# A change to a kernel

A Trainium2 kernel in raw Bass. Each change is traced through the code before it is run; then its result is given, and at the end why.

## The inputs

From the reference program:

~~~python
kernel_name = 'mk_hybrid_d2_jaxref_r8_0ae5a7'
~~~

The reference program's inputs, by name, type and shape:

~~~text
L0_attn_a_x: float32 [1, 2048, 128]
L0_attn_a_W_in: float32 [512, 128]
L0_attn_a_conv_w: float32 [256, 1, 4]
L0_attn_a_conv_b: float32 [256]
L0_attn_a_W_B: float32 [64, 256]
L0_attn_a_W_C: float32 [256, 64]
L0_attn_a_D_param: float32 [256]
L0_attn_a_W_out: float32 [128, 256]
L0_attn_a_ln_gamma: float32 [128]
L0_attn_a_ln_beta: float32 [128]
L0_attn_b_Wq: float32 [128, 128]
L0_attn_b_bq: float32 [128]
L0_attn_b_Wk: float32 [128, 128]
L0_attn_b_bk: float32 [128]
L0_attn_b_Wv: float32 [128, 128]
L0_attn_b_bv: float32 [128]
L0_attn_b_Wo: float32 [128, 128]
L0_attn_b_bo: float32 [128]
L0_attn_b_W1: float32 [128, 512]
L0_attn_b_b1: float32 [512]
L0_attn_b_W2: float32 [512, 128]
L0_attn_b_b2: float32 [128]
L0_attn_b_ln1_w: float32 [128]
L0_attn_b_ln1_b: float32 [128]
L0_attn_b_ln2_w: float32 [128]
L0_attn_b_ln2_b: float32 [128]
L0_ffn_Wr: float32 [128, 9]
L0_ffn_Wg: float32 [9, 128, 352]
L0_ffn_Wu: float32 [9, 128, 352]
L0_ffn_Wd: float32 [9, 352, 128]
L1_attn_a_Wq: float32 [128, 128]
L1_attn_a_Wk: float32 [128, 128]
L1_attn_a_Wv: float32 [128, 128]
L1_attn_a_Wo: float32 [128, 128]
L1_attn_b_bind_key: float32 [128]
L1_attn_b_unbind_key: float32 [128]
L1_attn_b_gate: float32 [1]
L1_attn_b_decay: float32 []
L1_ffn_norm1_w: float32 [128]
L1_ffn_norm2_w: float32 [128]
L1_ffn_wq: float32 [128, 128]
L1_ffn_wk: float32 [128, 128]
L1_ffn_wv: float32 [128, 128]
L1_ffn_wo: float32 [128, 128]
L1_ffn_router_w: float32 [128, 8]
L1_ffn_sh_gate: float32 [128, 256]
L1_ffn_sh_up: float32 [128, 256]
L1_ffn_sh_down: float32 [256, 128]
L1_ffn_e_gate: float32 [8, 128, 256]
L1_ffn_e_up: float32 [8, 128, 256]
L1_ffn_e_down: float32 [8, 256, 128]
~~~

## The kernel

This version passes the check below. Parts that the changes do not touch are left out, as marked.

~~~python
import concourse.bass as bass
from concourse import mybir
from contextlib import ExitStack
from functools import partial
fp32 = mybir.dt.float32
bf16 = mybir.dt.bfloat16
fp32r = mybir.dt.float32r
u32 = mybir.dt.uint32
ALU = mybir.AluOpType
ACT = mybir.ActivationFunctionType
AX = mybir.AxisListType
P = 128
N_TOK = 2048
D = 128
TILES = N_TOK // P
CHUNK = 512
CHUNKS = N_TOK // CHUNK
TPC = CHUNK // P
# ... lines 19 to 39 left out
    def after(self, n):
        return self.sem, self.at + n
    def passed(self, n):
        self.at = self.at + n
class Core:
# ... lines 45 to 49 left out
    def sbuf(self, name, shape, dt=fp32):
        return self.ctx.enter_context(self.nc.sbuf_tensor(name, shape, dt))
    def layer(self, buffers):
        held = ExitStack()
        self.layers = self.layers + 1
        made = {name: held.enter_context(self.nc.sbuf_tensor(f"{name}_{self.layers}", shape, dt))
                for name, shape, dt in buffers}
# ... lines 57 to 61 left out
class Chain:
    def __init__(self, engine, steps):
        self.engine = engine
# ... lines 65 to 70 left out
    def link(self, ins):
        self.mark(ins)
        self.engine.wait_ge(*self.steps.after(self.offset + self.n))
def along(row):
    return row.rearrange("p (o d) -> p o d", o=1).broadcast_to((P, TILES, D))
def bank(c, n, width=CHUNK):
    return c.ps[:, n * CHUNK:n * CHUNK + width]
# ... lines 78 to 115 left out
    def step(ins):
        ins.then_inc(built.sem, 1)
        n_built[0] += 1
        pool.wait_ge(*built.after(n_built[0]))
    def keep(view, width, base, coef, step_, fill):
        step(pool.affine_select(out=view, in_=view, compare_op=ALU.is_ge, fill=fill, base=base,
                                pattern=[[step_, width]], channel_multiplier=coef))
    step(pool.tensor_copy(c.ident16[:], c.ident[:]))
    step(pool.memset(c.flip[:], 0.0))
    for total in (0, D):
        step(pool.affine_select(out=c.flip[:], in_=c.flip[:], compare_op=ALU.not_equal, fill=1.0,
                                base=-total, pattern=[[1, P]], channel_multiplier=1))
    step(pool.iota(c.expert_ids_i[:], pattern=[[1, 16]], base=0, channel_multiplier=0))
    step(pool.tensor_copy(c.expert_ids[:], c.expert_ids_i[:]))
    for n, back in enumerate(WINDOWS):
        for first in (False, True):
            m = c.mask_q[:, n, 1 if first else 0, :]
            step(pool.memset(m, 0.0))
            keep(m, 2 * P, P, 1, -1, MASKED)
            keep(m, 2 * P, back - P, -1, 1, MASKED)
            if first:
                keep(m, 2 * P, -P, 0, 1, MASKED)
        m = c.mask_k[:, n, :]
        step(pool.memset(m, 0.0))
        keep(m, 2 * P, 0, -1, 1, MASKED)
        keep(m, 2 * P, back, 1, -1, MASKED)
    return n_built[0]
def load_later_constants(c, sp):
    n_loaded = 0
    loaded = c.count("const_later_loaded")
    def load(dst, src):
        sp.dma_start(dst, src).then_inc(loaded.sem, 16)
    columns = [(name, dst) for name, dst in c.columns.items() if not name.startswith("L0_attn_a")]
    for name, dst in columns:
        for n in range(dst.shape[1]):
            load(dst[:, n:n + 1], c.i[name][n * P:(n + 1) * P].rearrange("(p o) -> p o", o=1))
            n_loaded += 1
    for name, dst in c.rows.items():
        if not name.startswith("L0_attn_a"):
            load(dst, c.i[name].partition_broadcast(P))
            n_loaded += 1
    load(c.w1[:], c.i["L0_attn_b_W1"])
    load(c.w2[:], c.i["L0_attn_b_W2"].rearrange("(n p) d -> p n d", p=P))
    load(c.router0[:], c.i["L0_ffn_Wr"])
    load(c.router1[:], c.i["L1_ffn_router_w"])
    n_loaded += 4
    for n, name in enumerate(c.proj_names):
        load(c.proj[:, n, :], c.i[name])
        n_loaded += 1
    for s, name in enumerate(("bind", "unbind")):
        key = c.i[f"L1_attn_b_{name}_key"].rearrange("(o n) -> o n", o=1)
        for half in range(2):
            load(c.keys_twice[s:s + 1, half * D:(half + 1) * D], key)
            n_loaded += 1
    sp.wait_ge(*loaded.after(16 * n_loaded))
    return n_loaded
def later_constants_stage(c):
    n_loaded = [0]
    n_built = [0]
    with c.nc.Block() as block:
        @block.sync
        def _(sp):
            n_loaded[0] = load_later_constants(c, sp)
        @block.gpsimd
        def _(pool):
            n_built[0] = build_later_constants(c, pool)
    c.count("const_later_loaded").passed(16 * n_loaded[0])
    c.count("const_later_built").passed(n_built[0])
def norm_stage(c, src, dst, rms=False, transpose=False, scale=None, shift=None, first=False, router=None, onto=None,
               experts=None):
    nc = c.nc
    eps = RMS_EPS if rms else LN_EPS
    chain_s = c.count("dve_chain")
    stats_ready = c.count("norm_stats_ready")
    rstd_ready = c.count("norm_rstd_ready")
    tile_ready = c.count("norm_tile_ready")
    bank_ready = c.count("norm_bank_ready")
    bank_taken = c.count("norm_bank_taken")
    links = [0]
    logits_ready = c.count("router_logits_ready")
# ... lines 196 to 201 stand in the diff
            def statistics(g):
                tiles = slice(g * TPC, (g + 1) * TPC)
                for t in range(g * TPC, (g + 1) * TPC):
                    ins = nc.vector.bn_stats(c.bn[:, t, :], src[:, t, :])
                chain.link(ins)
                for t in range(g * TPC, (g + 1) * TPC):
                    ins = nc.vector.bn_aggr(c.mv[:, t, :], c.bn[:, t, :])
                if rms:
                    chain.link(ins)
                    mean = c.mv[:, tiles, 0]
                    chain.link(nc.vector.tensor_tensor(c.mean2[:, tiles], mean, mean, ALU.mult))
                    ins = nc.vector.tensor_tensor(c.mv[:, tiles, 1], c.mv[:, tiles, 1], c.mean2[:, tiles], ALU.add)
                ins.then_inc(stats_ready.sem, 1)
            def normalise(g):
                dve.wait_ge(*rstd_ready.after(2 * (g + 1)))
                for t in range(g * TPC, (g + 1) * TPC):
                    if rms:
                        ins = nc.vector.tensor_scalar(dst[:, t, :], src[:, t, :], c.rstd[:, t:t + 1], None, ALU.mult)
                    else:
                        ins = nc.vector.tensor_scalar(dst[:, t, :], src[:, t, :], c.mv[:, t, 0:1], c.rstd[:, t:t + 1],
                                                      ALU.subtract, ALU.mult)
                    ins.then_inc(tile_ready.sem, 1)
            lag = 2 if router is None else 1
            for g in range(CHUNKS + lag):
                if g < CHUNKS:
# ... lines 227 to 232 stand in the diff
            for g in range(CHUNKS):
                tiles = slice(g * TPC, (g + 1) * TPC)
                pool.wait_ge(*stats_ready.after(g + 1))
                pool.tensor_scalar(c.rstd[:, tiles], c.mv[:, tiles, 1], eps, None, ALU.add).then_inc(rstd_ready.sem, 1)
                pool.wait_ge(*rstd_ready.after(2 * g + 1))
                pool.tensor_tensor(c.rstd[:, tiles], c.rstd[:, tiles], c.minus_half[:, tiles], ALU.pow)\
                    .then_inc(rstd_ready.sem, 1)
            if onto is not None:
                pool.tensor_tensor(onto[:], onto[:], src[:], ALU.add).then_inc(summed.sem, 1)
        if experts is not None:
            @block.sync
            def _(sp):
                for p in range(2):
                    load_expert(c, sp, p, [w[p] for w in experts])
        if first:
            @block.sync
            def _(sp):
                n_loaded[0] = load_first_layer(c, sp)
        def route(pe, k):
# ... lines 252 to 258 stand in the diff
            @block.tensor
            def _(pe):
                for t in range(TILES):
                    pe.wait_ge(*tile_ready.after(t + 1))
                    out = bank(c, t // TPC)[:, (t % TPC) * P:(t % TPC + 1) * P]
                    ins = nc.tensor.transpose(out, dst[:, t, :], c.ident[:])
                    if t % TPC == TPC - 1:
                        ins.then_inc(bank_ready.sem, 1)
                        if router is not None and t > TPC:
                            route(pe, t // TPC - 1)
                if router is not None:
                    route(pe, CHUNKS - 1)
            @block.scalar
            def _(act):
                for b in range(CHUNKS):
                    act.wait_ge(*bank_ready.after(b + 1))
                    out = c.ht[:, b * CHUNK:(b + 1) * CHUNK]
                    if scale is None:
                        nc.scalar.activation(out, bank(c, b), ACT.Copy).then_inc(bank_taken.sem, 1)
                    else:
                        nc.scalar.activation(out, bank(c, b), ACT.Identity, scale=scale,
                                             bias=shift if shift is not None else 0.0).then_inc(bank_taken.sem, 1)
    chain_s.passed(links[0])
    stats_ready.passed(CHUNKS)
    rstd_ready.passed(2 * CHUNKS)
    tile_ready.passed(TILES)
    if router is not None:
        logits_ready.passed(CHUNKS)
    if onto is not None:
        summed.passed(1)
    if first:
        c.count("const_first_layer_loaded").passed(16 * n_loaded[0])
    if transpose:
        bank_ready.passed(CHUNKS)
        bank_taken.passed(CHUNKS)
def state_space_stage(c):
    nc = c.nc
    proj_ready = c.count("ss_proj_ready")
    proj_taken = c.count("ss_proj_taken")
    conv_ready = c.count("ss_conv_ready")
    u_ready = c.count("ss_u_ready")
    bu_ready = c.count("ss_bu_ready")
    bu_taken = c.count("ss_bu_taken")
    state_ready = c.count("ss_state_ready")
    y_ready = c.count("ss_y_ready")
    y_taken = c.count("ss_y_taken")
    out_ready = c.count("ss_out_ready")
    added = c.count("ss_added")
    chain_s = c.count("dve_chain")
    blocks = INNER // P
    xin, u, gate = c.big[:, 0:2, :], c.big[:, 2:4, :], c.big[:, 4:6, :]
    bu, state = c.bu, c.state
    PAD = TAPS - 1
    beta_added = c.count("ss_beta_added")
    links = [0]
    n_loaded = [0]
    n_built = [0]
    with nc.Block() as block:
        @block.sync
        def _(sp):
            n_loaded[0] = load_later_constants(c, sp)
        @block.gpsimd
        def _(pool):
            n_built[0] = build_later_constants(c, pool)
            pool.tensor_tensor(c.x[:], c.x[:], along(c.rows["L0_attn_a_ln_beta"]), ALU.add).then_inc(beta_added.sem, 1)
        @block.tensor
        def _(pe):
            def project(k):
                for b in range(2 * blocks):
                    n = k * 2 * blocks + b
                    if n >= 8:
                        pe.wait_ge(*proj_taken.after(n - 7))
                    nc.tensor.matmul(bank(c, n % 8), c.w_in[:, b * P:(b + 1) * P],
                                     c.ht[:, k * CHUNK:(k + 1) * CHUNK], start=True, stop=True).then_inc(proj_ready.sem, 1)
            def into_state(k):
                pe.wait_ge(*u_ready.after(blocks * (k + 1)))
                if k >= 2:
                    pe.wait_ge(*bu_taken.after(k - 1))
                for b in range(blocks):
                    ins = nc.tensor.matmul(bank(c, k % 2)[0:STATE, :], c.w_b[:, b, :], u[:, b, k * CHUNK:(k + 1) * CHUNK],
# ... lines 339 to 348 left out
            def output(k):
# ... lines 350 to 352 left out
                for t in range(k * TPC, (k + 1) * TPC):
                    for b in range(blocks):
                        ins = nc.tensor.matmul(bank(c, 6 + k % 2)[:, (t % TPC) * P:(t % TPC + 1) * P],
# ... lines 356 to 399 left out
        def _(dve):
            chain = Chain(dve, chain_s)
            def conv(k):
# ... lines 403 to 407 left out
                for back in range(1, TAPS):
                    chain.link(ins)
# ... lines 410 to 423 left out
            def gated(k):
# ... lines 425 to 429 left out
                chain.link(ins)
# ... lines 431 to 433 left out
            def add(k):
                dve.wait_ge(*out_ready.after(k + 1))
                tiles = c.h[:, k * TPC:(k + 1) * TPC, :]
                nc.vector.tensor_tensor(tiles, tiles, bank(c, 6 + k % 2).rearrange("p (t d) -> p t d", d=D), ALU.add).then_inc(added.sem, 1)
            chain.link(nc.vector.memset(c.decay[:], 0.95))
# ... lines 439 to 448 left out
            links[0] = chain.n
# ... lines 450 to 464 left out
def add_stage(c, dst, term, scale_row=None):
# ... lines 466 to 468 left out
    with nc.Block() as block:
        @block.vector
        def _(dve):
            chain = Chain(dve, chain_s)
            if scale_row is not None:
                chain.link(nc.vector.tensor_tensor(term[:], term[:], along(scale_row), ALU.mult))
            chain.link(nc.vector.tensor_tensor(dst[:], dst[:], term[:], ALU.add))
            links[0] = chain.n
    chain_s.passed(links[0])
def hologram_stage(c):
# ... lines 479 to 489 left out
    with nc.Block() as block:
# ... lines 491 to 501 left out
        def _(pe):
# ... lines 503 to 510 left out
            for t in range(TILES):
                ins = nc.tensor.matmul(bank(c, 4 + t // TPC)[:, (t % TPC) * P:(t % TPC + 1) * P],
                                       c.big[:, 0, t * P:(t + 1) * P], c.circ_a[:], start=True, stop=True)
                if t % TPC == TPC - 1:
                    ins.then_inc(out_ready.sem, 1)
        @block.vector
        def _(dve):
# ... lines 518 to 524 left out
            nc.vector.tensor_tensor_scan(c.big[:, 0, :], c.decay[:, 0:1].broadcast_to((P, N_TOK)), c.ht[:], 0.0,
                                         ALU.mult, ALU.add).then_inc(scan_ready.sem, 1)
            for k in range(CHUNKS):
                dve.wait_ge(*out_ready.after(k + 1))
                tiles = c.h[:, k * TPC:(k + 1) * TPC, :]
                nc.vector.tensor_tensor(tiles, tiles, bank(c, 4 + k).rearrange("p (t d) -> p t d", d=D), ALU.add).then_inc(added.sem, 1)
# ... lines 531 to 533 left out
def project_stage(c, w, bq=None, bk=None, bv=None):
# ... lines 535 to 545 left out
    with nc.Block() as block:
        @block.tensor
        def _(pe):
            for n in range(2):
                for k in range(CHUNKS):
                    nc.tensor.matmul(bank(c, n * CHUNKS + k), c.proj[:, w + n, :], c.ht[:, k * CHUNK:(k + 1) * CHUNK],
                                     start=True, stop=True).then_inc(qk_ready.sem, 1)
            for t in range(TILES):
                if t % TPC == 0:
                    pe.wait_ge(*q_taken.after(2 * (t // TPC + 1)))
                ins = nc.tensor.matmul(bank(c, t // TPC)[:, (t % TPC) * P:(t % TPC + 1) * P], c.ht[:, t * P:(t + 1) * P],
                                       c.proj[:, w + 2, :], start=True, stop=True)
                if t % TPC == TPC - 1:
                    ins.then_inc(v_ready.sem, 1)
        @block.scalar
        def _(act):
# ... lines 562 to 568 left out
            for k in range(CHUNKS):
                act.wait_ge(*v_ready.after(k + 1))
                nc.scalar.activation(c.v[:, k * TPC:(k + 1) * TPC, :].rearrange("p t d -> p (t d)"), bank(c, k),
# ... lines 572 to 614 left out
def heads_stage(c, window=None, biases=()):
# ... lines 616 to 633 left out
    before = BEFORE[window] if not full else 0
# ... lines 635 to 643 left out
    def step_tensor(pe, p, i, with_max, with_exp):
# ... lines 645 to 697 left out
        def pv_window():
            v = c.v_head[:, 1 - p]
            half = EXP_UNITS * (1 - p)
            for j in range(TPC):
                if with_max and j >= 2:
                    shift_rows(pe, s, j - 2)
                for own in range(2):
                    for g in range(4):
                        t = TPC * g + j
# ... lines 707 to 754 left out
    def shift_rows(pe, s, k):
# ... lines 756 to 759 left out
        for j in range(TPC):
            ins = nc.tensor.matmul(bank(c, SHIFT_BANKS[k])[SHIFT_AT:SHIFT_AT + PARTS, j * P:(j + 1) * P],
                                   c.shift[:, :, k * TPC + j], c.ident16[:], start=True, stop=True)
# ... lines 763 to 928 left out
def fetch_outputs(c, engine, n, k):
    at = OUT_ROWS * k + n * HD
    return engine.dma_start(c.big[0:(HEADS - 2) * HD, n, k * CHUNK:(k + 1) * CHUNK], c.out_dram[0:HEADS - 2, at:at + HD, :])
def fetch_late_output(c, engine, n, head):
    rows = c.out_dram[head].rearrange("(k r) q -> r k q", k=CHUNKS)[n * HD:(n + 1) * HD]
    return engine.dma_start(c.big[head * HD:(head + 1) * HD, n, :].rearrange("r (k q) -> r k q", k=CHUNKS), rows)
def output_stage(c, w, dst):
# ... lines 936 to 941 left out
    with nc.Block() as block:
# ... lines 943 to 951 left out
        def _(dve):
# ... lines 953 to 958 left out
            for k in range(CHUNKS):
                dve.wait_ge(*out_ready.after(k + 1))
                tiles = dst[:, k * TPC:(k + 1) * TPC, :]
                nc.vector.tensor_tensor(tiles, tiles, bank(c, k).rearrange("p (t d) -> p t d", d=D), ALU.add).then_inc(added.sem, 1)
        @block.tensor
        def _(pe):
            for t in range(TILES):
                if t % TPC == 0:
                    pe.wait_ge(*ctx_ready.after(t // TPC + 1))
                ins = nc.tensor.matmul(bank(c, t // TPC)[:, (t % TPC) * P:(t % TPC + 1) * P], c.big[:, 0, t * P:(t + 1) * P],
                                       c.proj[:, w + 3, :], start=True, stop=True)
                if t % TPC == TPC - 1:
# ... lines 971 to 976 left out
def feed_forward_stage(c, dst):
# ... lines 978 to 983 left out
    with nc.Block() as block:
        @block.tensor
        def _(pe):
            def down(k):
# ... lines 988 to 990 left out
                for t in range(TPC):
# ... lines 992 to 995 left out
            for k in range(CHUNKS):
                for b in range(blocks):
# ... lines 998 to 1000 left out
                    nc.tensor.matmul(bank(c, n % 4), c.w1[:, b * P:(b + 1) * P], c.ht[:, k * CHUNK:(k + 1) * CHUNK],
# ... lines 1002 to 1015 left out
        def _(dve):
            for k in range(CHUNKS):
                dve.wait_ge(*out_ready.after(k + 1))
                tiles = dst[:, k * TPC:(k + 1) * TPC, :]
                nc.vector.tensor_tensor(tiles, tiles, bank(c, 4 + k % 2).rearrange("p (t d) -> p t d", d=D), ALU.add)\
# ... lines 1021 to 1025 left out
def load_expert(c, sp, p, weights):
    loaded = c.count(f"moe_weights_loaded_{p}")
    g, u, d = weights
    inner = g.shape[1]
# ... lines 1030 to 1035 left out
def experts_stage(c, router, soft_of_probs, gate_w, up_w, down_w, inner, shared=None):
# ... lines 1037 to 1059 left out
    E = router.shape[1]
# ... lines 1061 to 1082 left out
    def expert_tensor(pe, p, i):
# ... lines 1084 to 1094 left out
                ins.then_inc(ready.sem, 1)
        def down(k, tiles):
            if 0 in tiles:
                pe.wait_ge(*hid_ready.after(n * UNITS + (k + 1) * J))
                if k >= 2 or type(n) is not int or n > 0:
                    pe.wait_ge(*out_added.after(n * CHUNKS + k - 1))
            for t in tiles:
                for j in range(J):
                    m = sizes[j]
                    ins = nc.tensor.matmul(bank(c, 4 + k % 2)[:, t * P:(t + 1) * P], c.hid[0:m, k % 2, j, t * P:(t + 1) * P],
                                           c.wd[0:m, p, j, :], start=(j == 0), stop=(j == J - 1))
            if TPC - 1 in tiles:
                ins.then_inc(out_ready.sem, 1)
        for k in range(CHUNKS):
            if type(n) is int and n == 0:
                pe.wait_ge(*low_ready.after(k + 1))
            for j in range(J):
                up(k, j)
                if k:
                    down(k - 1, range(j * TPC // J, (j + 1) * TPC // J))
        down(CHUNKS - 1, range(TPC))
    def expert_scalar(act, p, i):
        n = 2 * i + p
        for unit in range(UNITS):
            m = sizes[unit % J]
            act.wait_ge(*gate_ready.after(n * UNITS + unit + 1))
            if unit >= 2 or type(n) is not int or n > 0:
                act.wait_ge(*hid_ready.after(n * UNITS + unit - 1))
            nc.scalar.activation(c.silu[0:m, unit % 2, :], bank(c, unit % 2)[0:m], ACT.Silu).then_inc(silu_ready.sem, 1)
            if type(n) is int and n == 0 and unit == J - 1:
                router_scalar(act)
            if unit == UNITS // 2 and (type(n) is not int or n < 2 * PAIRS):
                high_weights(act, 1 - p, i + p)
    def add(dve, p, n, k, weighted):
        dve.wait_ge(*out_ready.after(n * CHUNKS + k + 1))
        if k == 0 and weighted:
            dve.wait_ge(*cw_staged.after(n + 1))
        for t in range(TPC):
            tile = c.x[:, k * TPC + t, :]
            out = bank(c, 4 + k % 2)[:, t * P:(t + 1) * P]
            if weighted:
                ins = nc.vector.scalar_tensor_tensor(tile, out, c.cw_now[:, p, k * TPC + t:k * TPC + t + 1], tile,
                                                     ALU.mult, ALU.add)
            else:
                ins = nc.vector.tensor_tensor(tile, tile, out, ALU.add)
        ins.then_inc(out_added.sem, 1)
    def expert_vector(dve, p, i, weighted=True):
        n = 2 * i + p
        for k in range(CHUNKS):
            for j in range(J):
                unit = k * J + j
                m = sizes[j]
                dve.wait_ge(*silu_ready.after(n * UNITS + unit + 1))
                dve.wait_ge(*up_ready.after(n * UNITS + unit + 1))
                if j == 0 and (k >= 2 or type(n) is not int or n > 0):
                    dve.wait_ge(*out_ready.after(n * CHUNKS + k - 1))
                nc.vector.tensor_tensor(c.hid[0:m, k % 2, j, :], c.silu[0:m, unit % 2, :], bank(c, 2 + unit % 2)[0:m],
                                        ALU.mult).then_inc(hid_ready.sem, 1)
            if type(n) is int and n == 0 and k == 0:
                router_vector(dve)
            if k:
                add(dve, p, n, k - 1, weighted)
            elif type(n) is not int or n > 0:
                add(dve, 1 - p, n - 1, CHUNKS - 1, True)
    def expert_pool(pool, p, i):
        n = 2 * i + p
        if type(n) is not int or n > 1:
            pool.wait_ge(*out_added.after((n - 1) * CHUNKS))
        if type(n) is int and n == 0:
            pool.wait_ge(*cw_ready.after(1))
        src = c.cw[:, n, :] if type(n) is int else c.cw[:, bass.ds(n, 1), :].rearrange("p o t -> p (o t)")
        pool.tensor_copy(c.cw_now[:, p, :], src).then_inc(cw_staged.sem, 1)
    def router_scalar(act):
        act.wait_ge(*shifted_ready.after(1))
        nc.scalar.activation(c.probs[:, :, 0:E], c.logits[:, :, 0:E], ACT.Exp).then_inc(router_exp.sem, 1)
        act.wait_ge(*shifted_ready.after(2))
        nc.scalar.activation(c.top_gap[:], c.top_gap[:], ACT.Exp).then_inc(router_exp.sem, 1)
    def router_vector(dve):
        chain = Chain(dve, chain_s)
        v = nc.vector
# ... lines 1175 to 1187 stand in the diff
            chain.link(v.tensor_tensor(c.pick[:, :, 0:E], c.ids_wide(E), wide(c.top_f[:, :, 1:2]), ALU.is_equal))
            dve.wait_ge(*router_exp.after(1))
            chain.link(v.reduce_sum(c.total[:], c.probs[:, :, 0:E], AX.X))
            chain.link(v.reciprocal(c.total[:], c.total[:]))
            chain.link(v.tensor_tensor(c.pick[:, :, 0:E], c.pick[:, :, 0:E], c.probs[:, :, 0:E], ALU.mult))
            chain.link(v.reduce_sum(c.second[:], c.pick[:, :, 0:E], AX.X))
            chain.link(v.tensor_scalar(c.second[:], c.second[:], 1.0, None, ALU.subtract))
            v.tensor_tensor(c.top_gap[:], c.second[:], c.total[:], ALU.mult).then_inc(shifted_ready.sem, 1)
        else:
            v.tensor_tensor(c.top_gap[:], c.top[:, :, 1], c.top[:, :, 0], ALU.subtract).then_inc(shifted_ready.sem, 1)
        dve.wait_ge(*router_exp.after(2))
        chain.link(v.tensor_scalar(c.total[:], c.top_gap[:], 1.0, None, ALU.add))
        chain.link(v.reciprocal(c.total[:], c.total[:]))
        chain.link(v.tensor_tensor(c.second[:], c.top_gap[:], c.total[:], ALU.mult))
        out = c.cw[:, 0:E, :].rearrange("p e t -> p t e")
        for n, weight in enumerate((c.total, c.second)):
            chain.link(v.tensor_tensor(c.pick[:, :, 0:E], c.ids_wide(E), wide(c.top_f[:, :, n:n + 1]), ALU.is_equal))
            w3 = wide(weight[:].rearrange("p (t o) -> p t o", o=1))
            chain.link(v.tensor_tensor(c.probs[:, :, 0:E] if n else out, c.pick[:, :, 0:E], w3, ALU.mult))
        v.tensor_tensor(out, out, c.probs[:, :, 0:E], ALU.add).then_inc(cw_ready.sem, 1)
        links[0] = chain.n
    with nc.Block() as block:
        @block.sync
        def _(sp):
            with sp.Fori(1, PAIRS) as i:
                load(sp, 0, i)
                load(sp, 1, i)
            load(sp, 0, PAIRS, shared)
        @block.tensor
        def _(pe):
            expert_tensor(pe, 0, 0)
            expert_tensor(pe, 1, 0)
            with pe.Fori(1, PAIRS) as i:
                expert_tensor(pe, 0, i)
                expert_tensor(pe, 1, i)
            expert_tensor(pe, 0, PAIRS)
        @block.scalar
        def _(act):
            high_weights(act, 0, 0)
            for k in range(CHUNKS):
                cols = slice(k * CHUNK, (k + 1) * CHUNK)
                nc.scalar.activation(c.ht_part[:, 0, cols], c.ht[:, cols], ACT.Copy).then_inc(high_ready.sem, 1)
            expert_scalar(act, 0, 0)
            expert_scalar(act, 1, 0)
            with act.Fori(1, PAIRS) as i:
                expert_scalar(act, 0, i)
                expert_scalar(act, 1, i)
            expert_scalar(act, 0, PAIRS)
        @block.vector
        def _(dve):
            for k in range(CHUNKS):
                cols = slice(k * CHUNK, (k + 1) * CHUNK)
                dve.wait_ge(*high_ready.after(k + 1))
                nc.vector.tensor_tensor(c.ht_part[:, 1, cols], c.ht[:, cols], c.ht_part[:, 0, cols], ALU.subtract)\
                    .then_inc(low_ready.sem, 1)
            expert_vector(dve, 0, 0)
            expert_vector(dve, 1, 0)
            with dve.Fori(1, PAIRS) as i:
                expert_vector(dve, 0, i)
                expert_vector(dve, 1, i)
            expert_vector(dve, 0, PAIRS, weighted=shared is None)
            add(dve, 0, 2 * PAIRS, CHUNKS - 1, shared is None)
        @block.gpsimd
        def _(pool):
            low_weights(pool, 0, 0)
            low_weights(pool, 1, 0)
            expert_pool(pool, 0, 0)
            expert_pool(pool, 1, 0)
            with pool.Fori(1, PAIRS) as i:
                low_weights(pool, 0, i)
                expert_pool(pool, 0, i)
                low_weights(pool, 1, i)
                expert_pool(pool, 1, i)
            low_weights(pool, 0, PAIRS)
            if shared is None:
                expert_pool(pool, 0, PAIRS)
    N = 2 * PAIRS + 1
    for p in range(2):
        weights_loaded[p].passed((PAIRS + 1 - p) * LOADS * 16)
    for s, n in ((weights_high, N * 2), (weights_split, N * SPLITS), (high_ready, CHUNKS), (low_ready, CHUNKS),
# ... lines 1268 to 1282 left out
def hybrid_stack(nc, i, out, layers="abcdefgh"):
    with ExitStack() as ctx:
# ... lines 1285 to 1289 left out
        c.ht = c.sbuf("ht", [P, N_TOK])
# ... lines 1291 to 1307 left out
        c.logits = c.sbuf("logits", [P, TILES, 16])
        c.probs = c.sbuf("probs", [P, TILES, 16])
        c.pick = c.sbuf("pick", [P, TILES, 16])
        c.top = c.sbuf("top", [P, TILES, 8])
        c.top_i = c.sbuf("top_i", [P, TILES, 8], u32)
# ... lines 1313 to 1340 left out
        c.ps = ctx.enter_context(nc.psum_tensor("ps", [P, 8 * CHUNK], fp32))
# ... lines 1342 to 1355 left out
        def experts(norm, router, soft_of_probs, weights, inner, shared=None):
# ... lines 1357 to 1361 left out
            with held:
# ... lines 1363 to 1365 left out
                norm(router=router, experts=[i[w] for w in weights])
                experts_stage(c, router, soft_of_probs, *(i[w] for w in weights), inner,
# ... lines 1368 to 1431 left out
def kernel(**inputs):
# ... lines 1433 to 1438 left out
    for name, a in inputs.items():
# ... lines 1440 to 1444 left out
        aps[name] = nc.dram_tensor(f"in_{name}_dram", a.shape, _mybir.dt.from_np(a.dtype), kind="ExternalInput").ap()
# ... lines 1446 to 1449 left out
~~~

## The check

Each version is built for the chip and then run in the instruction-level simulator with its race detector on. The run must end, and the outputs must be finite and agree with the reference within bounds. A version can fail by a data race, a semaphore race, a deadlock, NaN or inf, wrong values, a read of memory that it has not written, or a refusal by the build. The simulator fills memory that was never written with NaN and refuses most reads of bytes that still belong to an earlier tile.

## Change 1, to the kernel above

~~~diff
--- before.py
+++ after.py
@@ -196,6 +196,18 @@
     summed = c.count("norm_onto_summed")
     n_loaded = [0]
     with nc.Block() as block:
+        def rank(chain):
+            E = router.shape[1]
+            for k in range(CHUNKS):
+                tiles = range(k * TPC, (k + 1) * TPC)
+                chain.engine.wait_ge(*logits_ready.after(k + 1))
+                logits = bank(c, 4 + k, TPC * 16).rearrange("p (t e) -> p t e", e=16)[:, :, 0:E]
+                chain.link(nc.vector.tensor_copy(c.logits[:, k * TPC:(k + 1) * TPC, 0:E], logits))
+                for t in tiles:
+                    ins = nc.vector.max(c.top[:, t, :], c.logits[:, t, 0:E])
+                chain.link(ins)
+                for t in tiles:
+                    nc.vector.max_index(c.top_i[:, t, :], c.top[:, t, :], c.logits[:, t, 0:E])
         @block.vector
         def _(dve):
             chain = Chain(dve, chain_s)
@@ -227,6 +239,8 @@
                     statistics(g)
                 if g >= lag:
                     normalise(g - lag)
+            if router is not None:
+                rank(chain)
             links[0] = chain.n
         @block.gpsimd
         def _(pool):
@@ -252,7 +266,7 @@
             pe.wait_ge(*bank_taken.after(k + 1))
             E = router.shape[1]
             for t in range(k * TPC, (k + 1) * TPC):
-                ins = nc.tensor.matmul(bank(c, 6)[:, t * 16:t * 16 + E], c.ht[:, t * P:(t + 1) * P], router[:, 0:E],
+                ins = nc.tensor.matmul(bank(c, 4 + k)[:, (t % TPC) * 16:(t % TPC) * 16 + E], c.ht[:, t * P:(t + 1) * P], router[:, 0:E],
                                        start=True, stop=True)
             ins.then_inc(logits_ready.sem, 1)
         if transpose:
@@ -1175,13 +1189,6 @@
         logits = c.logits[:, :, 0:E]
         def wide(a):
             return a.broadcast_to((P, TILES, E))
-        chain.link(v.tensor_copy(logits, bank(c, 6, TILES * 16).rearrange("p (t e) -> p t e", e=16)[:, :, 0:E]))
-        for t in range(TILES):
-            ins = v.max(c.top[:, t, :], c.logits[:, t, 0:E])
-        chain.link(ins)
-        for t in range(TILES):
-            ins = v.max_index(c.top_i[:, t, :], c.top[:, t, :], c.logits[:, t, 0:E])
-        chain.link(ins)
         v.tensor_tensor(logits, logits, wide(c.top[:, :, 0:1]), ALU.subtract).then_inc(shifted_ready.sem, 1)
         chain.link(v.tensor_copy(c.top_f[:], c.top_i[:, :, 0:2]))
         if soft_of_probs:
~~~

### Trace

1. The diff, hunk by hunk.
 - Hunk 1 adds `rank(chain)` to `norm_stage`. For each chunk k it waits on `logits_ready`, copies PSUM bank 4+k to `c.logits`, then runs `max` into `c.top` and `max_index` into `c.top_i`.
 - Hunk 2 calls `rank(chain)` at the end of the vector body when a router is given, before `links[0] = chain.n`.
 - Hunk 3 moves the router matmul output from bank 6, column `t * 16`, to bank 4+k, column `(t % TPC) * 16`.
 - Hunk 4 removes the copy, the 16 `max` and 16 `max_index` calls and their three links from `router_vector`.

2. Shapes in `rank`. `bank(c, 4 + k, TPC * 16)` is `c.ps[:, (4+k)*512 : (4+k)*512+64]`. For k=0 that is columns 2048 to 2111, and for k=3 it is 3584 to 3647, inside the 4096 columns of `c.ps`. The rearrange with e=16 gives [128, 4, 16], cut to [128, 4, E]. The destination `c.logits[:, 4k:4k+4, 0:E]` has the same shape. VectorE may read PSUM, and the copy has one PSUM input.

3. Are the columns read all written? `route(pe, k)` runs t from 4k to 4k+3 and writes `(t % TPC) * 16` to `+ E`. For k=2, t=8..11 writes offsets 0, 16, 32, 48 in bank 6. The read takes tokens 0..3 with e from 0 to E, exactly those columns. The gap columns E..15 are neither written nor read. Every matmul has `start=True, stop=True`, so clearing written bits for the bank cannot damage a group in progress. The number of columns matches on all four trips.

4. Can the vector read collide with a PE write in the same bank? The Trainium skill's PSUM page says that two engines at one bank and quadrant at once raise a collision, even at disjoint columns. Transposes write bank `t // TPC`, so 0..3, and ACT reads banks 0..3. Logits for chunk k are alone in bank 4+k. PE calls `route` at t=7 (k=0), t=11 (k=1), t=15 (k=2), and after the loop (k=3). DVE reads bank 4 after `logits_ready.after(1)`, while PE may be writing bank 5, 6 or 7. Nothing returns to bank 4 in this block. With the old layout all four chunks shared bank 6 and an early read would have collided; the move to 4+k in hunk 3 closes this.

5. The semaphore. `ins.then_inc(logits_ready.sem, 1)` fires on the last matmul of each chunk, giving base+1 to base+4. The waits are base+1, +2, +3, +4. Only PE increments it, and matmuls complete in program order, so value k+1 covers all four matmuls of chunk k. At the end `logits_ready.passed(CHUNKS)` moves the base by 4 for the next router stage. The increments were already there, and the base already advanced by the same four.

6. Could the new waits make a cycle? With the router `lag` is 1, so the DVE loop runs g=0..4: statistics 0, statistics 1 with normalise 0, and so on to normalise 3 at g=4. All 16 `tile_ready` increments are issued before `rank`. PE's transposes need only `tile_ready`; ACT needs `bank_ready`; `route(3)` needs `bank_taken.after(4)`, which ACT gives after bank 3. None of these waits on anything from `rank`. The pool's last `stats_ready` wait and its `rstd_ready` work also precede it. There is no cycle.

7. Same-engine dependencies. The VectorE page warns that its DRAIN does not make a read after a write safe.
 - Copy to `c.logits`, then `max`: `chain.link(...)` on the copy waits for it.
 - `max` to `c.top`, then `max_index`: `chain.link(ins)` is on the fourth `max`. The queue is strict FIFO, and the removed code used the same last-of-loop link over sixteen.
 - `max_index` of chunk k is followed by the copy of chunk k+1, which writes other rows of `c.logits`: tokens 4(k+1) on. There is no overlap in `c.top` either.

8. Chain counting. `rank` adds two links per chunk, eight in all, and `links[0] = chain.n` comes after the call, so `chain_s.passed(links[0])` includes them. In `router_vector` the three removed links shrink `chain.n`, and `links[0] = chain.n` there reads the shorter count. Both follow the actual number. No literal constant for the chain is printed.

9. The four `max_index` calls of chunk 3 carry no increment and no link. Who orders their `c.top_i` writes before `chain.link(v.tensor_copy(c.top_f[:], c.top_i[:, :, 0:2]))`, and their reads of `c.logits` before `v.tensor_tensor(logits, logits, ...)`? The old code had `chain.link(ins)` there. Now the separation is the end of the `with nc.Block()` of `norm_stage` and the start of the one in `experts_stage`. The kernel leans on that edge for completion elsewhere: `c.ht`, written by ACT with `bank_taken`, is read by ACT in `experts_stage` with no wait on `bank_taken`. Those instructions do carry increments, unlike these four. Whether the edge drains VectorE itself is not in a printed line. There is also DVE work between: the four low-part subtracts behind `high_ready`, then expert 0's `hid` products of chunk 0 behind `silu_ready` and `up_ready`, before `router_vector` runs. Those are later instructions on the same FIFO engine, but an unlinked one alone is not a proof of completion for a detector. This remains the weak place.

10. Router stage after the removal. The first instruction reads `c.logits` and `c.top`. Chunk 3's `max` and copy were linked in `rank`, so both are complete. It raises `shifted_ready` to 1, as before; ACT's `shifted_ready.after(1)` then reads the logits for `Exp`. `c.top_f` is still linked before the `is_equal` use. The second `shifted_ready` increment is unchanged. The bank 6 read has gone.

11. Banks 4 and 5 in `experts_stage`. `down` writes bank `4 + k % 2`. Its first write waits on `hid_ready`, which DVE raises only after everything in the earlier block, including the linked copies out of banks 4 and 5. So those PSUM reads are ordered before the overwrite.

12. Storage. `c.logits`, `c.top`, `c.top_i` come from `c.sbuf` in `hybrid_stack`, not from a layer, so they exist during the norm stage and no space is added. E is the same router width for `max` as before, so the operand sizes are the ones used previously.

13. Weighing. Banks, counts, columns and links agree. The riskiest new access is the `top_i` write of the last `max_index` group, separated from its reader by the block end; the PSUM reads are closed by `chain.engine.wait_ge(*logits_ready.after(k + 1))` with a bank per chunk. A pass is the expected result, with a data race over `c.top_i` or `c.logits` as the remaining alternative.

Verdict before the run: it passes the check (chance of passing: 80 in 100).

### Result

The version passed the check.

## Why change 1 passed

A near version failed with a data race:

~~~text
PsumBankConflict: PSUM bank conflict (core 0): DVE READ(ps) and the earlier PE WRITE(ps) both use PSUM bank 6, partitions 0-31, and nothing orders them: the earlier instruction is PE instruction #100 and engine DVE is only synchronized with PE instructions through #92.
Prior Instruction I-893 :  PE Matmult out=[dt.float32@ps_set+3184:[[4096, 128], [1, 9]]] in=[dt.float32@router0_set:[[9, 128], [1, 9]], dt.float32@ht_set+896:[[2048, 128], [1, 128]]] start_tensor_calc=True stop_tensor_calc=True tile_size=(128, 128) tile_position=(0, 0)  update:S[router_logits_ready]++1
[cut]
~~~

From that version to this one:

~~~diff
--- before.py
+++ after.py
@@ -202,5 +202,5 @@
                 tiles = range(k * TPC, (k + 1) * TPC)
                 chain.engine.wait_ge(*logits_ready.after(k + 1))
-                logits = bank(c, 6, TILES * 16).rearrange("p (t e) -> p t e", e=16)[:, k * TPC:(k + 1) * TPC, 0:E]
+                logits = bank(c, 4 + k, TPC * 16).rearrange("p (t e) -> p t e", e=16)[:, :, 0:E]
                 chain.link(nc.vector.tensor_copy(c.logits[:, k * TPC:(k + 1) * TPC, 0:E], logits))
                 for t in tiles:
@@ -267,5 +267,5 @@
             E = router.shape[1]
             for t in range(k * TPC, (k + 1) * TPC):
-                ins = nc.tensor.matmul(bank(c, 6)[:, t * 16:t * 16 + E], c.ht[:, t * P:(t + 1) * P], router[:, 0:E],
+                ins = nc.tensor.matmul(bank(c, 4 + k)[:, (t % TPC) * 16:(t % TPC) * 16 + E], c.ht[:, t * P:(t + 1) * P], router[:, 0:E],
                                        start=True, stop=True)
             ins.then_inc(logits_ready.sem, 1)
~~~

The easiest place to break is PSUM. `rank` makes VectorE read chunk k's logits while PE may still be issuing `route` for later chunks.

The near version shows this. Its message names a DVE read and an earlier PE write, both in bank 6. The write goes to `ps_set+3184`, which is 6 × 512 + 112, so t = 7, and `ht_set+896` is 7 × 128. This is the last matmul of `route(pe, 1)`.

DVE was synchronized through PE #92. Four transposes and four matmuls later is #100, so DVE had likely passed only `logits_ready.after(1)` and was copying chunk 0. Its columns were disjoint from the write. The rule is per bank and quadrant, as the message ("both use PSUM bank 6, partitions 0-31") and the Trainium skill's PSUM page say.

This version writes `bank(c, 4 + k)[:, (t % TPC) * 16:(t % TPC) * 16 + E]` and reads `bank(c, 4 + k, TPC * 16)`. Chunk 0 is in bank 4 and chunk 1 in bank 5, and the transposes stay in banks 0 to 3. Within one bank, `chain.engine.wait_ge(*logits_ready.after(k + 1))` orders the read after all four matmuls.

The old code read bank 6 only in `router_vector`, in a later block, when all routing was over. The pass does not settle behaviour on a chip.

The trace in hindsight. The forecast was right. Step 4 decided it: it found one bank per chunk and said that early reads of a shared bank 6 would have collided, which the near run shows. Its route order (t = 7, 11, 15, then after the loop) agrees with the message's gap from #92 to #100.

Step 9 left open chunk 3's unlinked `max_index` writes to `c.top_i`. The checker raised nothing there, so that doubt is settled for the simulator only. Whether the block end orders them is in no printed line or message. The trace did not check earlier stages' readers of banks 4 to 7. PE's `tile_ready` and `bank_taken` waits put the router matmuls after earlier VectorE and ScalarE work in queue order.

To carry over. When a PSUM read is moved early enough to overlap later matmuls of the same loop, check that no later matmul writes the same bank and quadrant, disjoint columns included, unless it first waits for that read. A semaphore count per chunk does not order the later chunks' writes.
